# A change to a kernel

A Trainium2 kernel in raw Bass. Each change is traced through the code before it is run; then its result is given, and at the end why.

## The inputs

From the reference program:

~~~python
kernel_name = 'mk_xattn_seq_d4_seqx_r8_47b00c'
~~~

The reference program's inputs, by name, type and shape:

~~~text
x: float32 [16, 56, 256]
ctx_1024: float32 [16, 1500, 128]
pos_1xS: int32 [1, 56]
mask_BxS2_bk0: bool [16, 1500]
mask_BxS_ik0: int32 [16, 56]
L0_xattn_W_mem: float32 [256, 128]
L0_xattn_W_gate: float32 [256, 512]
L0_xattn_b_gate: float32 [256]
L0_xattn_norm_w: float32 [256]
L1_xattn_ln_q_g: float32 [256]
L1_xattn_ln_q_b: float32 [256]
L1_xattn_Wq: float32 [256, 1024]
L1_xattn_Wkv: float32 [128, 2048]
L1_xattn_Wo: float32 [1024, 256]
L1_xattn_attn_gate: float32 [1]
L1_xattn_ln_ff_g: float32 [256]
L1_xattn_ln_ff_b: float32 [256]
L1_xattn_W1: float32 [256, 1024]
L1_xattn_W2: float32 [1024, 256]
L1_xattn_ff_gate: float32 [1]
L2_xattn_ln_in_w: float32 [256]
L2_xattn_ln_post_attn_w: float32 [256]
L2_xattn_ln_post_cross_w: float32 [256]
L2_xattn_v_qkv: float32 [256, 768]
L2_xattn_l_qkv: float32 [256, 768]
L2_xattn_v_dense: float32 [256, 256]
L2_xattn_l_dense: float32 [256, 256]
L2_xattn_cq_w: float32 [256, 128]
L2_xattn_ckv_w: float32 [128, 256]
L2_xattn_cdense_w: float32 [128, 256]
L2_xattn_v_gate: float32 [256, 688]
L2_xattn_v_up: float32 [256, 688]
L2_xattn_v_down: float32 [688, 256]
L2_xattn_l_gate: float32 [256, 688]
L2_xattn_l_up: float32 [256, 688]
L2_xattn_l_down: float32 [688, 256]
L3_xattn_ln_q_g: float32 [256]
L3_xattn_ln_q_b: float32 [256]
L3_xattn_Wq: float32 [256, 1024]
L3_xattn_Wkv: float32 [128, 2048]
L3_xattn_Wo: float32 [1024, 256]
L3_xattn_attn_gate: float32 [1]
L3_xattn_ln_ff_g: float32 [256]
L3_xattn_ln_ff_b: float32 [256]
L3_xattn_W1: float32 [256, 1024]
L3_xattn_W2: float32 [1024, 256]
L3_xattn_ff_gate: float32 [1]
~~~

## The kernel

This version passes the check below. Parts that the changes do not touch are left out, as marked.

~~~python
import numpy as np
import concourse.bass as bass
from concourse import mybir
from concourse.alu_op_type import AluOpType as ALU
from contextlib import ExitStack
F32 = mybir.dt.float32
F32R = mybir.dt.float32r
BF16 = mybir.dt.bfloat16
U8 = mybir.dt.uint8
I32 = mybir.dt.int32
ACT = mybir.ActivationFunctionType
AX = mybir.AxisListType
B, S, D, C, KEYS = 16, 56, 256, 128, 1500
PAD = 64
NT = B * PAD // 128
HEADS = 16
HQ = HEADS * S
RT = HQ // 128
KP, KT = 125, 12
CH = 3
CHK = KEYS // CH
DH = 64
INNER = HEADS * DH
FF = 4 * D
HD2, CHD = 16, 8
II = 688
IT = [(i, min(128, II - i)) for i in range(0, II, 128)]
VECTORS = [f"L{l}_{n}" for l in (1, 3) for n in ("ln_q_g", "ln_q_b", "ln_ff_g", "ln_ff_b")] + [
    "L2_ln_in_w", "L2_ln_post_attn_w", "L2_ln_post_cross_w"]
BIG = 3.3895313892515355e38
# ... lines 31 to 38 stand in the diff
        self.sem, self.n = sem, 0
    def step(self, by=1):
        self.n += by
        return self.sem, self.n
class Passed:
    def __init__(self, e):
        self.e, self.most = e, {}
    def wait_ge(self, sem, value):
        if value > self.most.get(sem.name, 0):
            self.most[sem.name] = value
            self.e.wait_ge(sem, value)
# ... lines 50 to 58 left out
def tokens(arr, k, half):
    return arr[:, k, :].rearrange("p (b q) -> p b q", b=B)[:, HALF * half:HALF * half + HALF, 0:S]
def real(ap):
    return ap.rearrange("p (b q) -> p b q", q=S)
def build(nc, io, out):
    with ExitStack() as ctx:
        def sem(name):
            return ctx.enter_context(nc.semaphore(name))
        def sbuf(name, width, dt=F32, scope=ctx):
            return scope.enter_context(nc.sbuf_tensor(name, [128, width], dt))[:, :]
        psum = [ctx.enter_context(nc.psum_tensor(f"bank{i}", [128, 512], F32)) for i in range(8)]
# ... lines 70 to 77 stand in the diff
        vecs = sbuf("vectors", 2 * len(VECTORS))
        gates = sbuf("gates", 4)
        mv = sbuf("stats", NT * 6).rearrange("p (t s) -> p t s", t=NT)
        mean_var = sbuf("mean_var", NT * 2).rearrange("p (t s) -> p t s", t=NT)
        st = sbuf("row_stats", 8 * NT).rearrange("p (a t) -> p a t", t=NT)
        expert = sbuf("expert", 2 * NT).rearrange("p (a t) -> p a t", t=NT)
        rope = sbuf("rope", 2 * HD2)
        causal = sbuf("causal", S)
        head8 = sbuf("head8", HEADS)
        head16 = sbuf("head16", 8)
        mx = sbuf("row_max", 4 * 8).rearrange("p (a c) -> p a c", a=4)
        self_st = sbuf("self_stats", 2 * 3 * 16).rearrange("p (i k c) -> p i k c", i=2, k=3)
        dense = ExitStack()
        XT = sbuf("x_T", 4 * B * PAD, scope=dense).rearrange("p (k n) -> p k n", k=4)
        A = sbuf("area", 12 * B * PAD, scope=dense)
        W = sbuf("weights", 10240, scope=dense)
        small = sbuf("small", 640, scope=dense)
        dense.close()
# ... lines 96 to 107 stand in the diff
        def vec(name, k):
            c = 2 * VECTORS.index(name) + k
            return vecs[:, c:c + 1]
        def head_queries(half, h):
            return QO[:, HALF * half:HALF * half + HALF, S * h:S * h + S]
        l0_p_T = [A[:, i * 3072:(i + 1) * 3072].rearrange("p (k c) -> p k c", k=KT) for i in range(2)]
        l0_scores = [A[:, 6144 + i * KEYS:6144 + (i + 1) * KEYS] for i in range(2)]
        l0_zeros = A[:, 9144:9144 + KEYS]
        L0W = W[:, 8192:10240]
        w_mem = L0W[:, 0:2 * C].rearrange("p (k c) -> p k c", k=2)
# ... lines 118 to 121 left out
        x0T = XT[:, 0:2, :].rearrange("p k (b q) -> p k b q", b=B)
        kt0 = [QO_flat[:, i * KEYS:(i + 1) * KEYS] for i in range(4)]
        kn0 = [QO_flat[:, 4 * KEYS + i * KT * C:4 * KEYS + (i + 1) * KT * C] for i in range(4)]
        at0 = 4 * KEYS + 4 * KT * C
        q0T_flat = QO_flat[:, at0:at0 + B * PAD]
        q0T = q0T_flat.rearrange("p (b q) -> p b q", b=B)
        mcT = QO_flat[:, at0 + B * PAD:at0 + 2 * B * PAD]
        mc_nat = A[:, 0:2048].rearrange("p (t d) -> p t d", t=NT)
        fused = A[:, 2048:4096].rearrange("p (t d) -> p t d", t=NT)
        junk = A[:, 4096:4352]
        XN = A[:, 8192:12288].rearrange("p (k t d) -> p k t d", k=2, t=NT)
        g_wq, g_wkT = w3(0, 2, INNER), w3(2048, 8, C)
        g_wo, g_w1, g_w2 = w3(4096, 8, D), w3(6144, 2, FF), w3(8192, 8, D)
        qT = A[:, 0:8 * B * S].rearrange("p (j n) -> p j n", j=8)
        aoT = A[:, 0:8 * B * PAD].rearrange("p (j n) -> p j n", j=8)
# ... lines 137 to 141 left out
        wcq, wckT, wcv, wcd = w3(8960, 2, C), W[:, 9216:9344], value_w[:, 0:C], value_w[:, C:C + D]
# ... lines 143 to 155 left out
        cqT = A[:, 0:B * S]
        WM = A[:, 1024:3072].rearrange("p (h c) -> p h c", h=HEADS)
        CV_flat = A[:, 0:HEADS * (C + CHD)]
        CV = A[:, 0:HEADS * C].rearrange("p (h c) -> p h c", h=HEADS)
        cx_flat = A[:, 3072:3072 + B * PAD]
        cxT = cx_flat.rearrange("p (k n) -> p k n", k=1)
        HT = A.rearrange("p (x n) -> p x n", x=12)
        s_join = sem("s_join")
        s_w = {n: sem(f"s_w_{n}") for n in ("l0", "l0b", "l1a", "l1b", "l2q", "l2t", "l2a", "l2b", "l3a", "l3b")}
        s_const, s_out = sem("s_const"), sem("s_out")
        s_zeroed = sem("s_zeroed")
        s_made, s_emptied_act, s_emptied_dve = sem("s_made"), sem("s_emptied_act"), sem("s_emptied_dve")
        prod = Products(s_made, {"act": s_emptied_act, "dve": s_emptied_dve})
# ... lines 169 to 181 stand in the diff
        s_types = sem("s_types")
        s_flags, s_rope, s_rot, s_rot_sum = sem("s_flags"), sem("s_rope"), sem("s_rotated"), sem("s_rotated_sum")
        s_sq, s_ssc, s_s1, s_se = (sem(f"s_self_{n}") for n in ("q", "scores", "shifted", "exp"))
        s_s2, s_stp, s_scp, s_scx, s_sco = (
            sem(f"s_self_{n}") for n in ("normed", "transposed", "copied", "sums", "out"))
        s_ctx, s_wm, s_cv, s_silu = sem("s_ctx_split"), sem("s_wm"), sem("s_cv"), sem("s_silu")
        def join(e, on, n):
            e.drain().then_inc(s_join, 1)
            on.wait_ge(s_join, ENGINES * n)
# ... lines 191 to 196 left out
        class Norm:
            def __init__(self, kind, masked, first=None):
                self.kind, self.masked = kind, masked
                self.g = self.bias = None
                if first is None:
                    self.bn = [stat_steps.step() for _ in range(NT)] if kind == "layer" else None
                    self.stat = [stat_steps.step() for _ in range(NT)]
# ... lines 204 to 206 left out
                self.mask = [row_steps.step() for _ in range(2)] if masked else []
                self.rows = [[row_steps.step() for _ in range(NT)]]
                if masked:
                    self.rows.append([row_act_steps.step() for _ in range(NT)])
                self.parts = {}
            def transposes(self, who):
                for m in range(2 if self.masked else 1):
                    for h in range(2):
                        for k in range(2):
                            self.parts[m, h, k] = prod.take(who)
# ... lines 217 to 221 left out
        q0_prod = [prod.take(either()) for _ in range(2)]
# ... lines 223 to 271 left out
        J = {"q0": 1, "l0": 2, "fused": 3, "l1q": 4, "l1": 5, "l1ff": 6, "flags": 7, "qkv": 8, "self": 9,
             "l2q": 10, "l2": 11, "l2post": 12, "mlp": 13, "l3q": 14, "l3": 15, "l3ff": 16}
# ... lines 274 to 286 left out
        def dve_rows(e, on, n):
            on.wait_ge(*n.stat[NT - 1])
            src, eps, scale = ((mean_var[:, :, 1], 1e-5, 1.0) if n.kind == "layer"
                               else (st[:, 3, :], 1e-6, 1.0 / D))
            e.tensor_scalar(st[:, 0, :], src, scale, eps, ALU.mult, ALU.add).then_inc(s_row, 1)
# ... lines 292 to 294 left out
            if n.masked:
                for m in range(2):
                    e.tensor_tensor(st[:, 4 + m, :], st[:, 2, :], expert[:, m, :], ALU.mult).then_inc(s_row, 1)
                on.wait_ge(*n.mask[0])
# ... lines 299 to 306 left out
        def dve_norm_out(e, on, n):
            for (m, h, k), i in n.parts.items():
                on.wait_ge(*prod.made[i])
                e.tensor_scalar(XT[:, 2 * m + k, 512 * h:512 * h + 512], bank(i)[:, :], vec(n.g, k), None,
                                ALU.mult).then_inc(s_emptied_dve, 1)
# ... lines 312 to 314 left out
        def act_masked_rows(e, on, n):
            on.wait_ge(*n.mask[1])
# ... lines 317 to 326 left out
        def dve_stats(e, on, n, t):
# ... lines 328 to 331 left out
            else:
                e.tensor_tensor_reduce(
                    out=XN[:, 1, t, :], in0=X[:, t, :], in1=X[:, t, :], scale=1.0, scalar=0.0,
                    op0=ALU.mult, op1=ALU.add, accum_out=st[:, 3, t:t + 1]).then_inc(s_stat, 1)
# ... lines 336 to 347 left out
        def empty(e, on, i, me, dst, src, scale):
# ... lines 349 to 351 left out
            if me == "act":
                e.activation(dst, src, ACT.Copy, scale=scale).then_inc(s_emptied_act, 1)
            else:
                e.tensor_scalar(dst, src, scale, None, ALU.mult).then_inc(s_emptied_dve, 1)
# ... lines 356 to 373 left out
        ctx_rows = io["ctx"].rearrange("b (p k) c -> b p (k c)", p=KP)
        def sp_l0_keysT(e, on):
            for b in range(B):
                if b >= 4:
                    on.wait_ge(s_sc, 3 * ((b - 4) // 2 + 1))
                e.dma_start(kt0[b % 4], io["ctxT"][b]).then_inc(s_l0_kt[b % 4], 16)
        def act_l0_keys(e, on, u):
            for b in (2 * u, 2 * u + 1):
                if u >= 2:
                    on.wait_ge(s_pv, u - 1)
                for lo, hi in ((0, 112), (112, KP)):
                    e.dma_start(kn0[b % 4][lo:hi, :], ctx_rows[b, lo:hi, :]).then_inc(s_l0_kn[b % 4], 16)
        def pe_l0(e, on):
            for s in range(L0U + 2):
# ... lines 388 to 396 left out
                if s >= 2:
# ... lines 398 to 400 left out
                    on.wait_ge(s_ov, u - 1)
# ... lines 402 to 409 left out
                    x.then_inc(s_pv, 1)
# ... lines 411 to 423 left out
        def l0_evacuate(e, on, u, c, done):
            on.wait_ge(s_tr, 3 * u + c + 1)
            on.wait_ge(s_pv, u - 1)
            dst = l0_p_T[u % 2][0:KP, 4 * c:4 * c + 4, 0:128]
            src = psum[3 + c][0:KP, :].rearrange("p (k r) -> p k r", k=4)
# ... lines 429 to 444 left out
        def dve_l0(e, on):
            for s in range(L0U + 2):
                if s < L0U:
                    for c in range(CH):
# ... lines 449 to 451 left out
                        e.tensor_tensor_reduce(
                            out=l0_scores[s % 2][:, c * CHK:(c + 1) * CHK], in0=psum[c][:, 0:CHK],
                            in1=l0_zeros[:, c * CHK:(c + 1) * CHK], scale=1.0, scalar=-BIG,
                            op0=ALU.add, op1=ALU.max, accum_out=mx[:, s % 2, c:c + 1]).then_inc(s_mx, 1)
# ... lines 456 to 458 left out
                if s >= 2:
                    u = s - 2
                    on.wait_ge(s_pv, u + 1)
                    e.tensor_copy(mcT[:, 128 * u:128 * u + 128], psum[6 + u % 2][:, 0:128]).then_inc(s_ov, 1)
                if s < L0U:
# ... lines 464 to 466 left out
                    e.tensor_scalar(l0_scores[s % 2], l0_scores[s % 2], mx[:, s % 2, 5:6], None,
                                    ALU.mult).then_inc(s_l0_norm, 1)
# ... lines 469 to 473 left out
        def sp_l0_gate(e, on):
            on.wait_ge(s_join, ENGINES * J["l0"])
            w = s_w["l0b"]
            e.dma_start(w_memT, io["W_memT"]).then_inc(w, 16)
            e.dma_start(w_gateT, io["W_gateT"].rearrange("(k p) n -> p k n", p=128)).then_inc(w, 16)
            e.dma_start(b_gate, io["b_gate"].to_broadcast([128, D])).then_inc(w, 16)
            e.dma_start(norm_w, io["norm_w"].to_broadcast([128, D])).then_inc(w, 16)
            e.dma_start(X, io["x"]).then_inc(w, 16)
            e.dma_start(vecs, io["vectors"]).then_inc(s_const, 16)
            e.dma_start(gates, io["gates"].to_broadcast([128, 4])).then_inc(s_const, 16)
# ... lines 484 to 501 left out
        def act_l0_gate(e, on):
# ... lines 503 to 506 left out
            for t, i in enumerate(gate_prod):
                on.wait_ge(*prod.emptied[i])
                e.activation(fused[:, t, :], fused[:, t, :], ACT.Sigmoid).then_inc(s_sig, 1)
            act_root(e, on, l0_var)
            join(e, on, J["fused"])
        def pool_l0_gate(e, on):
            on.wait_ge(s_w["l0b"], 80)
            for t in range(NT):
                on.wait_ge(*prod.emptied[mc_prod[t]])
                on.wait_ge(s_sig, t + 1)
                e.tensor_tensor(fused[:, t, :], fused[:, t, :], mc_nat[:, t, :], ALU.mult).then_inc(s_fuse, 1)
                on.wait_ge(s_fuse, 2 * t + 1)
                e.tensor_tensor(fused[:, t, :], fused[:, t, :], X[:, t, :], ALU.add).then_inc(s_fuse, 1)
            join(e, on, J["fused"])
        def dve_l0_gate(e, on):
# ... lines 522 to 524 left out
            def square_sums(t):
# ... lines 526 to 528 left out
                e.tensor_tensor_reduce(
                    out=junk, in0=fused[:, t, :], in1=fused[:, t, :], scale=1.0, scalar=0.0,
                    op0=ALU.mult, op1=ALU.add, accum_out=st[:, 3, t:t + 1]).then_inc(s_stat, 1)
            for t, i in enumerate(gate_prod):
                on.wait_ge(*prod.made[i])
                e.tensor_tensor(fused[:, t, :], bank(i)[:, 0:D], b_gate, ALU.add).then_inc(s_emptied_dve, 1)
# ... lines 535 to 538 left out
            e.tensor_scalar(st[:, 0, :], st[:, 3, :], 1.0 / D, 1e-6, ALU.mult, ALU.add).then_inc(s_row, 1)
# ... lines 540 to 542 left out
            for t in range(NT):
                e.scalar_tensor_tensor(X[:, t, :], fused[:, t, :], st[:, 2, t:t + 1], norm_w, ALU.mult,
                                       ALU.mult).then_inc(s_row, 1)
# ... lines 546 to 548 left out
        def sp_gated_a(e, on, l):
            w = s_w[f"l{l}a"]
            e.dma_start(g_wq, io[f"L{l}_Wq"].rearrange("(k p) n -> p k n", p=128)).then_inc(w, 16)
            e.dma_start(g_wkT, io[f"L{l}_WkT"].rearrange("(k p) n -> p k n", p=128)).then_inc(w, 16)
            e.dma_start(value_w, io[f"L{l}_Wkv"][:, INNER:2 * INNER]).then_inc(w, 16)
        def sp_gated_b(e, on, l):
            w = s_w[f"l{l}b"]
            e.dma_start(g_wo, io[f"L{l}_Wo"].rearrange("(k p) n -> p k n", p=128)).then_inc(w, 16)
            e.dma_start(g_w1, io[f"L{l}_W1"].rearrange("(k p) n -> p k n", p=128)).then_inc(w, 16)
            e.dma_start(g_w2, io[f"L{l}_W2"].rearrange("(k p) n -> p k n", p=128)).then_inc(w, 16)
# ... lines 559 to 600 left out
        class Cross:
            def __init__(self, n, masked):
                self.n, self.masked = n, masked
                self.u0, self.g0, self.b0 = n * U, n * G, n * B
                self.masks = sum(1 for x in (True, False, True)[:n] if x) * B
                self.zeros = sum(1 for x in (True, False, True)[:n] if not x)
            def scores(self, u, c):
                return s_sc, 3 * (L0U + self.u0 + u) + c + 1
# ... lines 609 to 618 left out
            def high(self, u, c):
                return s_eh, 3 * (self.u0 + u) + c + 1
            def low(self, u, c):
                return s_el, 3 * (self.u0 + u) + c + 1
            def spread(self, g):
                return s_sp, self.g0 + g + 1
            def inverse(self, g):
# ... lines 626 to 639 stand in the diff
                return s_mb, self.masks + self.zeros + (b if self.masked else 0) + 1
            def first(self, k):
                return s_fl, 7 * self.n + k + 1
            def first_high(self, k):
                return s_fh, 7 * self.n + k + 1
            def keysT(self, b, c):
                return s_kt, 2 * (self.n * (B - 1) * CH + (b - 1) * CH + c + 1)
            def keys(self, b, c):
                return s_kn, 2 * (self.n * (B - 1) * CH + (b - 1) * CH + c + 1)
            def q(self, g):
# ... lines 650 to 684 stand in the diff
                    on.wait_ge(*layers[x.n - 1].mask(B - 1))
                else:
                    on.wait_ge(*layers[0].mask(B - 1))
# ... lines 688 to 698 stand in the diff
                    if u:
                        on.wait_ge(*x.maxima(u - 1, c))
                    cols = slice(c * CHK, (c + 1) * CHK)
                    for n, (i, j) in enumerate(((0, 0), (0, 1), (1, 0))):
                        m = e.matmul(psum[c][:, 0:CHK], QSs[i][g % 2][:, lo:lo + 128],
                                     KTs[j][b % 2][:, cols], start=(n == 0), stop=(n == 2))
# ... lines 705 to 720 stand in the diff
                on.wait_ge(*x.exp(u))
                for c in range(CH):
                    if u:
                        on.wait_ge(*x.low(u - 1, c))
                    for k in range(4):
                        m = e.transpose(psum[3 + c][0:KP, 128 * k:128 * k + 128],
                                        SB[u % 2][:, (4 * c + k) * KP:(4 * c + k + 1) * KP], ident)
                    m.then_inc(s_tr, 1)
            def spread(g):
                us = units_of(g)
                if g >= 2:
                    on.wait_ge(*x.o_out(g - 2))
                for i, u in enumerate(us):
                    on.wait_ge(*x.recip(u))
# ... lines 735 to 741 stand in the diff
                    sums(g, part, of)
                if 1 <= s <= U:
                    transposes(s - 1)
                    if units_of(group_of(s - 1))[-1] == s - 1:
                        spread(group_of(s - 1))
        def act_cross(e, on, x):
            def first_high(k, dst, src, sem, value):
                on.wait_ge(sem, value)
# ... lines 750 to 767 stand in the diff
                        on.wait_ge(*x.transposed(u, c))
                        e.copy(PTs[0][g % 2][0:KP, 4 * c:4 * c + 4, lo:lo + 128],
                               psum[3 + c][0:KP, :].rearrange("p (k r) -> p k r", k=4)).then_inc(s_eh, 1)
                    if units_of(g)[-1] == u:
                        n = 128 * len(units_of(g))
                        on.wait_ge(*x.spread(g))
                        if g >= 2:
                            on.wait_ge(*x.o_out(g - 2))
                        e.copy(inverse[g % 2][:, 0:n], psum[6 + g % 2][:, 0:n]).then_inc(s_in, 1)
                if s < U:
                    on.wait_ge(*x.negmax(s))
                    e.activation(SB[s % 2], SB[s % 2], ACT.Exp, bias=mx[:, s % 4, 3:4],
                                 accum_out=mx[:, s % 4, 4:5]).then_inc(s_ex, 1)
        def dve_cross(e, on, x):
            def first_low(k, dst, src, high):
                on.wait_ge(*x.first_high(k))
# ... lines 784 to 796 stand in the diff
                on.wait_ge(*x.mask(b))
                if u >= 2:
                    on.wait_ge(*x.transposed(u - 2, 2))
                    on.wait_ge(*x.exp(u - 2))
                for c in range(CH):
                    on.wait_ge(*x.scores(u, c))
                    e.tensor_tensor_reduce(
                        out=SB[u % 2][:, c * CHK:(c + 1) * CHK], in0=psum[c][:, 0:CHK],
                        in1=mb[:, c * CHK:(c + 1) * CHK], scale=1.0, scalar=-BIG,
                        op0=ALU.add, op1=ALU.max, accum_out=mx[:, u % 4, c:c + 1]).then_inc(s_mx, 1)
                on.wait_ge(*x.maxima(u, 2))
                e.tensor_reduce(mx[:, u % 4, 3:4], mx[:, u % 4, 0:3], AX.X, ALU.max, negate=True).then_inc(s_nx, 1)
            def o_out(g):
# ... lines 810 to 826 stand in the diff
                if 0 <= u < U:
                    on.wait_ge(*x.exp(u))
                    if u >= 4:
                        on.wait_ge(*x.spread(group_of(u - 4)))
                    e.reciprocal(mx[:, u % 4, 5:6], mx[:, u % 4, 4:5]).then_inc(s_rc, 1)
                for g, part, of in work_of(s):
                    if part == of - 1:
# ... lines 834 to 844 stand in the diff
        def pool_cross(e, on, x):
            def cut(high, low, src, sem, value, moving=False):
                if moving:
                    e.tensor_copy(high, src).then_inc(sem, 1)
                else:
                    e.tensor_scalar(high, src, 1.0, 1.0, ALU.mult, ALU.mult).then_inc(sem, 1)
                on.wait_ge(sem, value - 1)
                e.tensor_tensor(low, src, high.bitcast(F32), ALU.subtract).then_inc(sem, 1)
            def keysT(b, c):
                cols = slice(c * CHK, (c + 1) * CHK)
# ... lines 855 to 867 stand in the diff
                if g >= 2:
                    on.wait_ge(*x.scores(units_of(g - 2)[-1], 2))
                cut(QSs[0][g % 2][:, 0:n], QSs[1][g % 2][:, 0:n], QO[:, g // NG, lo:lo + n], *x.q(g), moving=True)
            def mask(b):
                on.wait_ge(*x.mask_loaded(b))
                if b >= 2:
                    on.wait_ge(*x.maxima((b - 1) * RT - 1, 2))
                e.tensor_scalar(MB[b % 2], mask_raw, -1.0, BIG, ALU.add, ALU.mult).then_inc(s_mb, 1)
            if not x.masked:
                e.memset(MB[0], 0.0).then_inc(s_mb, 1)
            else:
# ... lines 879 to 891 stand in the diff
            wb = s_w[f"l{g.l}b"]
            for (j, half), i in g.value.items():
                bank_free(on, i)
                for hh in range(2):
                    h = 2 * j + hh
                    x = e.matmul(bank(i)[64 * hh:64 * hh + 64, 0:HALF * S], value_w[:, DH * h:DH * h + DH],
                                 head_queries(half, h), start=True, stop=True)
# ... lines 899 to 903 left out
            for t, i in enumerate(g.wo):
# ... lines 905 to 918 left out
            for t, i in enumerate(g.down):
# ... lines 920 to 943 left out
        def pool_zero_pads(e, k):
            e.memset(A.rearrange("p (x q) -> p x q", q=PAD)[:, 0:k * B, S:PAD], 0.0).then_inc(s_zeroed, 1)
# ... lines 946 to 949 left out
        def sp_experts(e, on):
            for m, n in enumerate("vl"):
                e.dma_start(wqkv[:, 2 * m:2 * m + 2, :],
                            io[f"L2_{n}_qkv"].rearrange("(k p) n -> p k n", p=128)).then_inc(s_w["l2q"], 16)
                e.dma_start(wden[:, 2 * m:2 * m + 2, :],
                            io[f"L2_{n}_dense"].rearrange("(k p) n -> p k n", p=128)).then_inc(s_w["l2q"], 16)
            e.dma_start(types, io["types"]).then_inc(s_types, 16)
            e.dma_start(pos[0:S, :], io["pos"].to_broadcast([S, S])).then_inc(s_types, 16)
            e.dma_start(table[0:S, :], io["rope"]).then_inc(s_types, 16)
            e.dma_start(tidx[0:S, :], io["index"]).then_inc(s_types, 16)
            e.dma_start(head16, io["head16"]).then_inc(s_types, 16)
            e.dma_start(head8, io["head8"]).then_inc(s_types, 16)
            e.dma_start(causal, io["causal"]).then_inc(s_types, 16)
        def sp_l2a(e, on):
            on.wait_ge(s_join, ENGINES * J["l1ff"])
            w = s_w["l2a"]
            e.dma_start(wcq, io["L2_cq_w"].rearrange("(k p) n -> p k n", p=128)).then_inc(w, 16)
            e.dma_start(wckT, io["L2_ckT"]).then_inc(w, 16)
            e.dma_start(wcv, io["L2_ckv_w"][:, C:2 * C]).then_inc(w, 16)
            e.dma_start(wcd, io["L2_cdense_w"]).then_inc(w, 16)
        def dve_flags(e, on):
# ... lines 971 to 973 left out
            e.tensor_tensor(expert[:, 0, :], st[:, 6, :], st[:, 7, :], ALU.mult).then_inc(s_flags, 1)
# ... lines 975 to 999 left out
        def pe_qkv(e, on):
            pe_transposes(e, on, in_norm)
            norm_out(on, in_norm)
            on.wait_ge(s_w["l2q"], 64)
# ... lines 1004 to 1034 left out
        def dve_qkv(e, on):
# ... lines 1036 to 1038 left out
            for t in range(NT):
# ... lines 1040 to 1044 left out
                e.tensor_tensor(rotA[t % 2].rearrange("p (h c) -> p h c", c=HD2), qk, cb, ALU.mult).then_inc(s_rot, 1)
# ... lines 1046 to 1053 left out
        def pool_qkv(e, on):
            for t in range(NT):
                on.wait_ge(s_rot, 2 * t + 2)
                on.wait_ge(*prod.emptied[qk_prod[t]])
                e.tensor_tensor(rotA[t % 2], rotA[t % 2], rotB[t % 2], ALU.add).then_inc(s_rot_sum, 1)
            join(e, on, J["qkv"])
        def pe_self(e, on):
            def scores(i):
                on.wait_ge(s_sq, 4 * i + 4)
                on.wait_ge(s_s1, 4 * (i - 2) + 2)
                for b in range(2):
                    for j in range(8):
                        x = e.matmul(
                            psum[6 * (i % 2) + b][:, 64 * j:64 * j + S],
                            QB[i % 2][:, b, j // 4, 2 * (j % 4):2 * (j % 4) + 2, :].rearrange("p h q -> p (h q)"),
                            QKT[:, 2 + j // 4, 128 * i + 64 * b:128 * i + 64 * b + S], start=True, stop=True)
                x.then_inc(s_ssc, 1)
# ... lines 1071 to 1077 left out
            def sums(i):
                on.wait_ge(s_scp, 2 * i + 2)
                on.wait_ge(s_sco, 2 * i)
                for b in range(2):
                    for h in range(HEADS):
                        x = e.matmul(psum[4 + b][64 * b:64 * b + 64, HD2 * h:HD2 * h + HD2],
                                     ST[64 * b:64 * b + S, h // 2, 64 * (h % 2):64 * (h % 2) + 64],
                                     V[64 * b:64 * b + S, i, HD2 * h:HD2 * h + HD2], start=True, stop=True)
                x.then_inc(s_scx, 1)
# ... lines 1087 to 1097 left out
        def pool_self(e, on):
            for i in range(NT):
                on.wait_ge(s_ssc, i - 1)
                for b in range(2):
                    for k in range(2):
                        e.tensor_tensor(
# ... lines 1104 to 1106 left out
                            ALU.mult).then_inc(s_sq, 1)
# ... lines 1108 to 1112 left out
        def dve_self(e, on):
            def shift(i):
# ... lines 1115 to 1117 left out
                for b in range(2):
                    e.tensor_tensor(
# ... lines 1120 to 1122 left out
                        ALU.add).then_inc(s_s1, 1)
# ... lines 1124 to 1127 left out
            def normalise(i):
                rows = SS[i % 2][:, :, :, 0:S]
                on.wait_ge(s_se, i + 1)
                e.tensor_reduce(self_stat(i, 1), rows, AX.X, ALU.add).then_inc(s_s2, 1)
# ... lines 1132 to 1134 left out
                e.tensor_tensor(rows, rows, self_spread(self_stat(i, 2)), ALU.mult).then_inc(s_s2, 1)
# ... lines 1136 to 1141 left out
        def act_self(e, on):
            def copies(i):
                on.wait_ge(s_stp, i + 1)
                on.wait_ge(s_scx, i)
                for n in range(2):
                    e.copy(ST[:, 4 * n:4 * n + 4, :],
                           psum[2 + n][:, :].rearrange("p (j r) -> p j r", j=4)).then_inc(s_scp, 1)
            def outputs(i):
                on.wait_ge(s_scx, i + 1)
                for b in range(2):
                    e.copy(CN[64 * b:64 * b + 64, i, :], psum[4 + b][64 * b:64 * b + 64, 0:D]).then_inc(s_sco, 1)
# ... lines 1153 to 1193 left out
        def dve_l2q(e, on):
            for m in range(2):
                for t in range(NT):
                    e.tensor_scalar(XN[:, m, t, :], CN[:, t, :], expert[:, m, t:t + 1], None,
                                    ALU.mult).then_inc(s_ctx, 1)
# ... lines 1199 to 1205 left out
            e.tensor_tensor(
                WM, wckT.rearrange("p (o c) -> p o c", o=1).to_broadcast([128, HEADS, C]),
                head8.rearrange("p (h o) -> p h o", o=1).to_broadcast([128, HEADS, C]), ALU.mult).then_inc(s_wm, 1)
# ... lines 1209 to 1221 left out
        def sp_l2b(e, on):
            on.wait_ge(s_join, ENGINES * J["l2"])
            w = s_w["l2b"]
            for m, x in enumerate("vl"):
                for n, name in enumerate(("gate", "up")):
                    at = 4 * m + 2 * n
                    e.dma_start(wgu[:, at:at + 2, :],
                                io[f"L2_{x}_{name}"].rearrange("(k p) n -> p k n", p=128)).then_inc(w, 16)
                e.dma_start(wdown[:, 6 * m:6 * m + 5, :],
                            io[f"L2_{x}_down"][0:640, :].rearrange("(k p) n -> p k n", p=128)).then_inc(w, 16)
                e.dma_start(wdown[0:II - 640, 6 * m + 5, :], io[f"L2_{x}_down"][640:II, :]).then_inc(w, 16)
# ... lines 1233 to 1270 left out
        def pe_mlp(e, on):
# ... lines 1272 to 1284 left out
            for t, i in enumerate(dn_prod):
                bank_free(on, i)
                last = len(IT) - 1
                for m in range(2):
                    for n, (_, rows) in enumerate(IT):
# ... lines 1290 to 1294 left out
        def act_mlp(e, on):
            for m in range(2):
                for n, (i0, rows) in enumerate(IT):
# ... lines 1298 to 1303 left out
        def dve_mlp(e, on):
            for m in range(2):
                for n, (i0, rows) in enumerate(IT):
                    for half in range(2):
# ... lines 1308 to 1311 left out
                        e.tensor_tensor(dst, real(bank(i)[0:rows, 0:HALF * S]), dst,
                                        ALU.mult).then_inc(s_emptied_dve, 1)
            dve_residual(e, on, dn_prod, None, g3.q_norm)
            join(e, on, J["mlp"])
        def sync(e):
            on = Passed(e)
            w = s_w["l0"]
            e.dma_start(w_mem, io["W_mem"].rearrange("(k p) c -> p k c", p=128)).then_inc(w, 16)
            e.dma_start(XT[:, 0:2, :], io["xT"]).then_inc(w, 16)
            e.dma_start(ident, io["ident"]).then_inc(w, 16)
# ... lines 1322 to 1328 stand in the diff
            sp_experts(e, on)
            sp_l2a(e, on)
            sp_cross(e, on, layers[1])
            sp_l2b(e, on)
            on.wait_ge(*prod.made[gu_prod["up", 1, len(IT) - 1, 1]])
            sp_gated_a(e, on, 3)
            sp_cross(e, on, layers[2])
            on.wait_ge(s_join, ENGINES * J["l3"])
            sp_gated_b(e, on, 3)
            on.wait_ge(s_join, ENGINES * J["l3ff"])
# ... lines 1339 to 1341 left out
        def tensor(e):
# ... lines 1343 to 1347 left out
            pe_cross(e, on, layers[0])
# ... lines 1349 to 1354 left out
            pe_cross(e, on, layers[1])
# ... lines 1356 to 1359 left out
            pe_cross(e, on, layers[2])
# ... lines 1361 to 1435 left out
def kernel(**inputs):
# ... lines 1437 to 1439 left out
    key_order = np.arange(KEYS).reshape(KP, KT).T.reshape(-1)
    pad_T = np.zeros((D, B, PAD), np.float32)
    pad_T[:, :, :S] = g["x"].transpose(2, 0, 1)
    types = np.zeros((B, 2, PAD), np.int32)
# ... lines 1444 to 1448 left out
    part = np.arange(128)
    a = {
        "x": natural(g["x"]),
        "xT": np.ascontiguousarray(pad_T.reshape(2, 128, B * PAD).swapaxes(0, 1)),
        "ctx": g["ctx_1024"],
        "ctxT": np.ascontiguousarray(g["ctx_1024"][:, key_order].transpose(0, 2, 1)),
        "mask": np.ascontiguousarray(g["mask_BxS2_bk0"][:, key_order]),
# ... lines 1456 to 1460 left out
        "vectors": np.ascontiguousarray(np.concatenate(
            [g[n.replace("_", "_xattn_", 1)].reshape(2, 128).T for n in VECTORS], axis=1)),
# ... lines 1463 to 1467 left out
        "index": np.arange(S, dtype=np.float32).reshape(S, 1),
        "head16": ((part[:, None] // HD2 == np.arange(8)) * HD2 ** -0.5).astype(np.float32),
        "head8": (part[:, None] // CHD == np.arange(HEADS)).astype(np.float32),
        "causal": np.where(np.arange(S) <= part[:, None] % PAD, 0.0, -BIG).astype(np.float32),
        "L2_ckT": np.ascontiguousarray(g["L2_xattn_ckv_w"][:, :C].T),
    }
    for l in (1, 3):
        for n in ("Wq", "Wkv", "Wo", "W1", "W2"):
            a[f"L{l}_{n}"] = g[f"L{l}_xattn_{n}"]
        a[f"L{l}_WkT"] = np.ascontiguousarray(g[f"L{l}_xattn_Wkv"][:, :INNER].T)
# ... lines 1478 to 1484 stand in the diff
    build(nc, io, out)
    r = run_bass_kernel_spmd(nc, [{f"in_{n}": v for n, v in a.items()}], core_ids=[0])
    o = r.results[0]["out"]
    return np.ascontiguousarray(o.transpose(2, 0, 1, 3).reshape(B, S, D))
~~~

## The check

Each version is built for the chip and then run in the instruction-level simulator with its race detector on. The run must end, and the outputs must be finite and agree with the reference within bounds. A version can fail by a data race, a semaphore race, a deadlock, NaN or inf, wrong values, a read of memory that it has not written, or a refusal by the build. The simulator fills memory that was never written with NaN and refuses most reads of bytes that still belong to an earlier tile.

## Change 1, to the kernel above

~~~diff
--- before.py
+++ after.py
@@ -31,8 +31,10 @@
 HALF = B // 2
 L0U = B // 2
 U = B * RT
-NG = (RT + 1) // 2
+GROUPS = ((0, 2), (2, 2), (4, 3))
+NG = len(GROUPS)
 G = B * NG
+WIDE = 128 * max(n for _, n in GROUPS)
 ENGINES = 4
 class Steps:
     def __init__(self, sem):
@@ -70,8 +72,6 @@
         X = sbuf("x_nat", NT * D).rearrange("p (t d) -> p t d", t=NT)
         QO_flat = sbuf("q_and_o", B * HQ)
         QO = QO_flat.rearrange("p (b r) -> p b r", b=B)
-        kt_raw = sbuf("ctx_T", KEYS)
-        kn_raw = sbuf("ctx_nat", KT * C)
         mask_raw = sbuf("mask_bytes", KEYS, U8)
         value_w = sbuf("value_weights", INNER)
         ident = sbuf("ident", 128)
@@ -96,12 +96,17 @@
         att = ExitStack()
         def parts(name, width):
             return [[sbuf(f"{name}_{part}{i}", width, F32R, scope=att) for i in range(2)]
-                    for part in ("high", "low")]
-        KTs, KNs, QSs = parts("keys_T", KEYS), parts("keys_nat", KT * C), parts("q_stage", 256)
-        PTs = [[x.rearrange("p (k c) -> p k c", k=KT) for x in both] for both in parts("p_T", KT * 256)]
+                    for part in ("low", "high")][::-1]
+        staging = ExitStack()
+        kt_raw = [sbuf(f"ctx_T{i}", KEYS, scope=staging) for i in range(2)]
+        kn_at = [sbuf(f"at_keys_T_high{i}", KEYS, scope=staging) for i in range(2)]
+        kn_raw = [sbuf(f"ctx_nat{i}", KT * C, scope=staging) for i in range(2)]
+        staging.close()
+        KTs, KNs, QSs = parts("keys_T", KEYS), parts("keys_nat", KT * C), parts("q_stage", WIDE)
+        PTs = [[x.rearrange("p (k c) -> p k c", k=KT) for x in both] for both in parts("p_T", KT * WIDE)]
         SB = [sbuf(f"scores{i}", KEYS, scope=att) for i in range(2)]
         MB = [sbuf(f"mask{i}", KEYS, BF16, scope=att) for i in range(2)]
-        inverse = [sbuf(f"inverse{i}", 256, scope=att) for i in range(2)]
+        inverse = [sbuf(f"inverse{i}", WIDE, scope=att) for i in range(2)]
         att.close()
         def w3(lo, k, n):
             return W[:, lo:lo + k * n].rearrange("p (k n) -> p k n", k=k)
@@ -169,13 +174,15 @@
         s_l0_kt = [sem(f"s_l0_keysT{i}") for i in range(4)]
         s_l0_kn = [sem(f"s_l0_keys{i}") for i in range(4)]
         s_l0_norm, s_l0_ea, s_l0_ed = sem("s_l0_normed"), sem("s_l0_evac_act"), sem("s_l0_evac_dve")
-        s_ktl, s_knl, s_ml = sem("s_keysT_loaded"), sem("s_keys_loaded"), sem("s_mask_loaded")
+        s_ktl = [sem(f"s_keysT_loaded{i}") for i in range(2)]
+        s_knl = [sem(f"s_keys_loaded{i}") for i in range(2)]
+        s_ml = sem("s_mask_loaded")
         s_kt, s_kn, s_mb, s_q = sem("s_keysT_cut"), sem("s_keys_cut"), sem("s_mask"), sem("s_q_cut")
         s_fh, s_fl = sem("s_first_high"), sem("s_first_low")
         s_sc, s_mx, s_nx = sem("s_scores"), sem("s_max"), sem("s_negmax")
         s_ex, s_rc = sem("s_exp"), sem("s_recip")
         s_tr, s_eh, s_el = sem("s_transposed"), sem("s_high"), sem("s_low")
-        s_pv, s_os, s_ov = sem("s_sums"), sem("s_o_sum"), sem("s_o_out")
+        s_pv, s_ov = sem("s_sums"), sem("s_o_out")
         s_sp, s_in = sem("s_spread"), sem("s_inverse")
         s_gates, s_sig, s_fuse = sem("s_gates"), sem("s_sigmoid"), sem("s_fuse")
         s_stat, s_row, s_root, s_row_act = sem("s_stats"), sem("s_rows"), sem("s_root"), sem("s_rows_act")
@@ -626,14 +633,12 @@
                 return s_in, self.g0 + g + 1
             def sums(self, g):
                 return s_pv, L0U + self.g0 + g + 1
-            def o_sum(self, b, part):
-                return s_os, 2 * (self.b0 + b) + part + 1
             def o_out(self, g):
                 return s_ov, L0U + self.g0 + g + 1
             def keysT_loaded(self, b):
-                return s_ktl, 16 * (self.b0 + b + 1)
+                return s_ktl[b % 2], 16 * (self.b0 // 2 + b // 2 + 1)
             def keys_loaded(self, b):
-                return s_knl, 32 * (self.b0 + b + 1)
+                return s_knl[b % 2], 32 * (self.b0 // 2 + b // 2 + 1)
             def mask_loaded(self, b):
                 return s_ml, 16 * (self.masks + b + 1)
             def mask(self, b):
@@ -650,35 +655,34 @@
                 return s_q, 2 * (self.n * (G - 1) + g)
         layers = [Cross(0, True), Cross(1, False), Cross(2, True)]
         def units_of(g):
-            b, x = g // NG, g % NG
-            return [b * RT + j for j in (2 * x, 2 * x + 1) if j < RT]
+            first, n = GROUPS[g % NG]
+            return [g // NG * RT + first + j for j in range(n)]
         def group_of(u):
-            return u // RT * NG + (u % RT) // 2
+            return u // RT * NG + sum(1 for first, _ in GROUPS[1:] if u % RT >= first)
+        def column(u):
+            return 128 * (u - units_of(group_of(u))[0])
         def work_of(s):
-            for b in range(max(0, (s - 3) // RT - 1), B):
-                for g in range(b * NG, b * NG + NG):
-                    us = units_of(g)
-                    for n, u in enumerate(us):
-                        if u + 3 == s:
-                            yield g, n, len(us)
+            if 0 <= s - 4 < U:
+                us = units_of(group_of(s - 4))
+                yield group_of(s - 4), us.index(s - 4), len(us)
         FIRST_KT, FIRST_Q, FIRST_KN = (0, 2, 3), 1, (4, 5, 6)
         def sp_cross(e, on, x):
             def keysT(b):
-                if b:
-                    for c in range(CH):
-                        on.wait_ge(*(x.first(FIRST_KT[c]) if b == 1 else x.keysT(b - 1, c)))
-                e.dma_start(kt_raw, io["ctxT"][b]).then_inc(s_ktl, 16)
+                if b >= 2:
+                    on.wait_ge(*x.scores((b - 1) * RT - 1, 2))
+                e.dma_start(kt_raw[b % 2], io["ctxT"][b]).then_inc(s_ktl[b % 2], 16)
             def keys(b):
-                if b:
-                    on.wait_ge(*(x.first(FIRST_KN[2]) if b == 1 else x.keys(b - 1, 2)))
+                if b >= 2:
+                    on.wait_ge(*x.sums((b - 1) * NG - 1))
                 for lo, hi in ((0, 112), (112, KP)):
-                    e.dma_start(kn_raw[lo:hi, :], ctx_rows[b, lo:hi, :]).then_inc(s_knl, 16)
+                    e.dma_start(kn_raw[b % 2][lo:hi, :], ctx_rows[b, lo:hi, :]).then_inc(s_knl[b % 2], 16)
             def mask(b):
                 if x.masked:
                     if b:
                         on.wait_ge(*x.mask(b - 1))
                     e.dma_start(mask_raw, io["mask"][b:b + 1, :].to_broadcast([128, KEYS])).then_inc(s_ml, 16)
             if x.n:
+                on.wait_ge(s_join, ENGINES * J["l3q" if x.n == len(layers) - 1 else "l2q"])
                 on.wait_ge(*layers[x.n - 1].keysT(B - 1, 2))
                 on.wait_ge(*layers[x.n - 1].keys(B - 1, 2))
                 if layers[x.n - 1].masked:
@@ -688,11 +692,11 @@
             keysT(0), keys(0), mask(0)
             keysT(1), mask(1), keys(1)
             for b in range(2, B):
-                keysT(b), keys(b), mask(b)
+                mask(b), keysT(b), keys(b)
         def pe_cross(e, on, x):
             def scores(u):
                 g, b = group_of(u), u // RT
-                lo = 128 * ((u % RT) % 2)
+                lo = column(u)
                 on.wait_ge(*(x.q(g) if g else x.first(FIRST_Q)))
                 for c in range(CH):
                     on.wait_ge(*(x.keysT(b, c) if b else x.first(FIRST_KT[c])))
@@ -705,16 +709,16 @@
                     m.then_inc(s_sc, 1)
             def sums(g, part, of):
                 us, b = units_of(g), g // NG
-                steps = ((0, 0), (0, 1), (1, 0)) if len(us) == 2 else ((0, 0), (1, 0))
+                cols_g = slice(0, 128 * len(us))
                 on.wait_ge(*x.inverse(g))
                 for k in range(KT * part // of, KT * (part + 1) // of):
                     cols = slice(k * C, (k + 1) * C)
                     on.wait_ge(*(x.keys(b, k // 4) if b else x.first(FIRST_KN[k // 4])))
                     on.wait_ge(*x.low(us[-1], k // 4))
-                    for n, (i, j) in enumerate(steps):
-                        m = e.matmul(psum[6 + g % 2][:, 0:256], KNs[i][b % 2][0:KP, cols],
-                                     PTs[j][g % 2][0:KP, k, :], start=(k == 0 and n == 0),
-                                     stop=(k == KT - 1 and n == len(steps) - 1))
+                    for n, (i, j) in enumerate(((0, 0), (0, 1), (1, 0))):
+                        m = e.matmul(psum[6 + g % 2][:, cols_g], KNs[i][b % 2][0:KP, cols],
+                                     PTs[j][g % 2][0:KP, k, cols_g], start=(k == 0 and n == 0),
+                                     stop=(k == KT - 1 and n == 2))
                 if part == of - 1:
                     m.then_inc(s_pv, 1)
             def transposes(u):
@@ -735,7 +739,7 @@
                     m = e.transpose(psum[6 + g % 2][:, 128 * i:128 * i + 128],
                                     mx[:, u % 4, 5:6].to_broadcast([128, 128]), ident)
                 m.then_inc(s_sp, 1)
-            for s in range(U + 3):
+            for s in range(U + 4):
                 if s < U:
                     scores(s)
                 for g, part, of in work_of(s):
@@ -750,18 +754,19 @@
                 e.copy(dst, src).then_inc(s_fh, 1)
             def keysT(c):
                 cols = slice(c * CHK, (c + 1) * CHK)
-                first_high(FIRST_KT[c], KTs[0][0][:, cols], kt_raw[:, cols], *x.keysT_loaded(0))
+                first_high(FIRST_KT[c], KTs[0][0][:, cols], kt_raw[0][:, cols], *x.keysT_loaded(0))
             keysT(0)
-            e.copy(QSs[0][0], QO[:, 0, 0:256]).then_inc(s_fh, 1)
+            e.copy(QSs[0][0][:, 0:256], QO[:, 0, 0:256]).then_inc(s_fh, 1)
             keysT(1), keysT(2)
             for c in range(CH):
                 cols = slice(4 * c * C, 4 * (c + 1) * C)
-                first_high(FIRST_KN[c], KNs[0][0][0:KP, cols], kn_raw[0:KP, cols], *x.keys_loaded(0))
+                first_high(FIRST_KN[c], KNs[0][0][0:KP, cols], kn_raw[0][0:KP, cols],
+                           *x.keys_loaded(0))
             for s in range(U + 1):
                 u = s - 1
                 if u >= 0:
                     g = group_of(u)
-                    lo = 128 * ((u % RT) % 2)
+                    lo = column(u)
                     if g >= 2:
                         on.wait_ge(*x.sums(g - 2))
                     for c in range(CH):
@@ -784,13 +789,14 @@
                 e.tensor_tensor(dst, src, high.bitcast(F32), ALU.subtract).then_inc(s_fl, 1)
             def keysT(c):
                 cols = slice(c * CHK, (c + 1) * CHK)
-                first_low(FIRST_KT[c], KTs[1][0][:, cols], kt_raw[:, cols], KTs[0][0][:, cols])
+                first_low(FIRST_KT[c], KTs[1][0][:, cols], kt_raw[0][:, cols], KTs[0][0][:, cols])
             keysT(0)
-            first_low(FIRST_Q, QSs[1][0], QO[:, 0, 0:256], QSs[0][0])
+            first_low(FIRST_Q, QSs[1][0][:, 0:256], QO[:, 0, 0:256], QSs[0][0][:, 0:256])
             keysT(1), keysT(2)
             for c in range(CH):
                 cols = slice(4 * c * C, 4 * (c + 1) * C)
-                first_low(FIRST_KN[c], KNs[1][0][0:KP, cols], kn_raw[0:KP, cols], KNs[0][0][0:KP, cols])
+                first_low(FIRST_KN[c], KNs[1][0][0:KP, cols], kn_raw[0][0:KP, cols],
+                          KNs[0][0][0:KP, cols])
             def maxima(u):
                 b = u // RT
                 mb = MB[b % 2] if x.masked else MB[0]
@@ -810,17 +816,10 @@
                 us, b = units_of(g), g // NG
                 lo, n = 128 * (us[0] % RT), 128 * len(us)
                 acc = psum[6 + g % 2]
-                src = acc[:, 0:n]
                 on.wait_ge(*x.sums(g))
-                if len(us) == 1:
-                    src = inverse[g % 2][:, 128:256]
-                    e.tensor_copy(src, acc[:, 128:256]).then_inc(s_os, 1)
-                    on.wait_ge(*x.o_sum(b, 0))
-                    e.tensor_tensor(src, acc[:, 0:128], src, ALU.add).then_inc(s_os, 1)
-                    on.wait_ge(*x.o_sum(b, 1))
                 on.wait_ge(*x.inverse(g))
-                e.tensor_tensor(QO[:, b, lo:lo + n], src, inverse[g % 2][:, 0:n], ALU.mult).then_inc(s_ov, 1)
-            for s in range(U + 3):
+                e.tensor_tensor(QO[:, b, lo:lo + n], acc[:, 0:n], inverse[g % 2][:, 0:n], ALU.mult).then_inc(s_ov, 1)
+            for s in range(U + 4):
                 if s < U:
                     maxima(s)
                 u = s - 1
@@ -834,11 +833,10 @@
                         o_out(g)
                 if 0 <= u < U:
                     g = group_of(u)
-                    lo = 128 * ((u % RT) % 2)
+                    lo = column(u)
                     for c in range(CH):
                         high = PTs[0][g % 2][0:KP, 4 * c:4 * c + 4, lo:lo + 128]
-                        low = (PTs[1][g % 2][0:KP, 4 * c:4 * c + 4, lo:lo + 128] if len(units_of(g)) == 2
-                               else PTs[0][g % 2][0:KP, 4 * c:4 * c + 4, 128:256])
+                        low = PTs[1][g % 2][0:KP, 4 * c:4 * c + 4, lo:lo + 128]
                         on.wait_ge(*x.high(u, c))
                         e.tensor_tensor(low, psum[3 + c][0:KP, :].rearrange("p (k r) -> p k r", k=4),
                                         high.bitcast(F32), ALU.subtract).then_inc(s_el, 1)
@@ -855,13 +853,15 @@
                 on.wait_ge(*x.keysT_loaded(b))
                 if b >= 2:
                     on.wait_ge(*x.scores((b - 1) * RT - 1, 2))
-                cut(KTs[0][b % 2][:, cols], KTs[1][b % 2][:, cols], kt_raw[:, cols], *x.keysT(b, c))
+                cut(KTs[0][b % 2][:, cols], KTs[1][b % 2][:, cols], kt_raw[b % 2][:, cols],
+                    *x.keysT(b, c))
             def keys(b, c):
                 cols = slice(4 * c * C, 4 * (c + 1) * C)
                 on.wait_ge(*x.keys_loaded(b))
                 if b >= 2:
                     on.wait_ge(*x.sums((b - 1) * NG - 1))
-                cut(KNs[0][b % 2][0:KP, cols], KNs[1][b % 2][0:KP, cols], kn_raw[0:KP, cols], *x.keys(b, c))
+                cut(KNs[0][b % 2][0:KP, cols], KNs[1][b % 2][0:KP, cols], kn_raw[b % 2][0:KP, cols],
+                    *x.keys(b, c))
             def q(g):
                 us = units_of(g)
                 lo, n = 128 * (us[0] % RT), 128 * len(us)
@@ -879,13 +879,13 @@
                 mask(0)
             for s in range(U):
                 b, j = s // RT, s % RT
-                if j % 2 == 0 and group_of(s) + 1 < G:
+                if column(s) == 0 and group_of(s) + 1 < G:
                     q(group_of(s) + 1)
                 if b + 1 < B:
-                    if j < CH:
-                        keysT(b + 1, j)
-                    elif j < 2 * CH:
-                        keys(b + 1, j - CH)
+                    if 0 < j <= CH:
+                        keysT(b + 1, j - 1)
+                    elif j > CH:
+                        keys(b + 1, j - CH - 1)
                     elif x.masked:
                         mask(b + 1)
         def pe_gated(e, on, g, after):
@@ -1322,7 +1322,7 @@
             sp_l0_keysT(e, on)
             sp_l0_gate(e, on)
             sp_gated_a(e, on, 1)
-            on.wait_ge(s_join, ENGINES * J["fused"])
+            on.wait_ge(s_join, ENGINES * J["l1q"])
             sp_cross(e, on, layers[0])
             on.wait_ge(s_join, ENGINES * J["l1"])
             sp_gated_b(e, on, 1)
@@ -1478,7 +1478,7 @@
     for n in ("v_qkv", "l_qkv", "v_dense", "l_dense", "cq_w", "ckv_w", "cdense_w", "v_gate", "v_up",
               "v_down", "l_gate", "l_up", "l_down"):
         a[f"L2_{n}"] = g[f"L2_xattn_{n}"]
-    nc = bacc.Bacc("TRN2", target_bir_lowering=False, num_devices=1)
+    nc = bacc.Bacc("TRN2", target_bir_lowering=False, num_devices=1, dynamic_dma_scratch_size=1024)
     io = {n: nc.dram_tensor(f"in_{n}", v.shape, mybir.dt.from_np(v.dtype), kind="ExternalInput").ap()
           for n, v in a.items()}
     out = nc.dram_tensor("out", (2, S, NT, D), F32, kind="ExternalOutput").ap()
~~~

### Trace

1. The hunks, in the diff's order.
- `GROUPS`, `NG` (4 to 3), `G` (48), `WIDE` (384).
- `kt_raw`, `kn_raw` leave their own SBUF space.
- `parts` allocates low before high. A `staging` scope is allocated and closed before the parts, and QS, PT and `inverse` widen to 384.
- `s_ktl`, `s_knl` become pairs; `s_os` and `o_sum` go, with new loaded counts.
- `units_of`, `group_of`, `column`, `work_of` (lag 4); `sp_cross` gets new waits, a join wait and a new order.
- PE: `lo`, three-step `sums`, `cols_g`, range U+4.
- ACT and DVE: first cuts, `lo`, simplified `o_out`, `low`, range U+4.
- Pool: raw pair, moved slots for keys and mask.
- `sync`: join "l1q" in place of "fused". Bacc: `dynamic_dma_scratch_size=1024`.

2. Space, in fp32 words per partition. Outside the scope: X 2048, QO 14336, mask bytes 375, value_w 1024, ident 128, small tensors 22+4+48+16+64+16+32+56+16+8+32+96 = 410; sum 18321. The `att` scope: KT 6000, KN 6144, QS 4·384 = 1536, PT 4·4608 = 18432, SB 3000, MB 1500, inverse 768; sum 37380. `dense` is smaller at 27264. Total 55701 words = 222804 B. Trn2 has 229376 B, and the Trainium skill's SBUF page takes 16 KiB for descriptor scratch, which would leave 212992 and not fit. With 1024 B of scratch, 228352 remain: 5548 B spare, more than rounding about 50 tensors to 32 B costs. The visible DMAs are issued from SP and ACT, and the skill puts that scratch to SWDGE only. The meaning of the argument as bytes per partition is the natural reading but is not printed.

3. Aliases. `att` holds nothing when `staging` opens, so both start at one address. Staging: ctx_T0, ctx_T1, two of 1500, ctx_nat0, ctx_nat1. Att: keys_T_low0, low1, high0, high1, then keys_nat_low0, low1. Widths agree one by one, so `kt_raw[i]` is `KTs[1][i]` and `kn_raw[i]` is `KNs[1][i]`. `[::-1]` restores index 0 = high.

4. Does the in-place cut destroy its source early? Pool writes `high` from `src`, then `on.wait_ge(sem, value - 1)`, then `e.tensor_tensor(low, src, high.bitcast(F32), ALU.subtract)` with `low` equal to `src` element for element. The high read is complete before the overwrite, and each chunk has its own columns. For b = 0, ACT makes high and DVE waits `x.first_high(k)`. PE reads low only after `x.keysT`, `x.keys` or `x.first`. The F32R bytes PE reads are written by the cut, not left from the DMA.

5. Does a load overwrite a low part still in use? `keysT(2)` waits `scores(RT-1, 2)`, unit 6, the last of batch 0. `keysT(15)` waits unit 97, the last of batch 13. `keys(2)` waits `sums(2)`, the last group of batch 0; `keys(15)` waits `sums(41)`, the last of batch 13. Pool's cuts, and for batch 0 those of ACT and DVE, precede those matmuls, so the DMA is ordered after every reader.

6. The first two loads now land on dense memory. For layer 0, SP waits join 4·4 = 16 ("l1q"); for layers 1 and 2, "l2q" (40) and "l3q" (56). Each `join` drains an engine before its increment. Could SP block what those joins need? `sp_gated_a(1)` is ahead of the wait, `sp_l2a` ahead of layer 1, `sp_gated_a(3)` ahead of layer 2; `sp_l2b` follows only "l2". No cycle appears.

7. Load semaphores. Batch 0 and batch 1 use different semaphores. Batch 2k needs 16·(8n+k+1) on its semaphore, and 32·(8n+k+1) for the two halves of keys. The next increment on the same semaphore comes after the batch two back was consumed, so the DMA page's warning about two in-flight transfers on one count does not apply except to the two halves, which are awaited together at 32.

8. Group arithmetic. Batch 0: g0 = units 0,1; g1 = 2,3; g2 = 4,5,6; g3 = 7,8. `group_of(6)` = 2 and `column(6)` = 256. `q(2)` reads QO columns 512:896, width 384. Bank output 0:384 is 1536 B, inside one 2 KiB bank. For three units k runs 0–3, 4–7, 8–11; for two 0–5, 6–11. All twelve are covered, with start only at k = 0, n = 0. The first cut's 0:256 matches the two units of g0.

9. Is lag 4 enough? For g2 (4,5,6): transposes(6) and spread(2) are at PE step 7, and sums(2) starts at step 8 and ends at step 10. Low(6) on DVE is step 7; inverse(2) on ACT is step 7. They precede. Last unit 111 has its sums at step 115, within range(U+4).

10. Banks 6 and 7. spread(2) waits `o_out(0)`: sums(0) ends at step 5, DVE's o_out(0) is step 5, spread(2) step 7. spread(4), units 9,10, is at step 11 and waits o_out(2) at step 10. `sums` waits `x.inverse(g)`, so ACT has read the bank before PE overwrites it. `o_out` has one PSUM input. Dropping `s_os` removes only the fold it ordered.

11. PT reuse. ACT's high(u) for g = 4, u = 9, ACT step 10, waits sums(2), issued at PE step 10 before transposes(9). PE's sums need inverse(2) and low(6), both earlier. Tight, but closed. DVE's low follows `x.high`, which carries the same order. QS: q(g) waits the scores of g−2; q(3) at Pool s = 4 waits unit 3, ready before unit 7.

12. The ring `mx[:, u % 4]` with a three-unit group: recip(8) waits spread(group_of(4)) = spread(2), issued at PE step 7 needing recip(6). No cycle; units 4, 5 and 6 use slots 0, 1, 2.

13. Pool schedule: j = 0 mask(b+1), j = 1–3 keysT, j = 4–6 keys. mask(2) at s = 7 waits maxima(6), the last user of MB[0]. Its load waits only mask(1), made at s = 0. keys(2) at s = 11 needs sums(2), PE step 10; q for units 9,10 is issued at s = 7 and for 11–13 at s = 9, so PE can reach it. SP's `mask(3)` follows keys(2) and is needed at s = 14. No cycle. s_kt, s_kn and s_mb totals are unchanged.

14. Weighing: the riskiest access is the raw load into the low buffers, closed by `x.scores((b - 1) * RT - 1, 2)`, `x.sums((b - 1) * NG - 1)` and the join wait. The residue is the builder's treatment of the reduced scratch. The forecast is a pass.

Verdict before the run: it passes the check (chance of passing: 84 in 100).

### Result

The version passed the check. It also gave the right result on a Trainium2 chip.

## Why change 1 passed

A near version deadlocked:

~~~text
DeadlockException: Deadlock detected!
simulate(): machine quiescent with 19 timeline(s) still parked — deadlock:
  core 0 I-103: parked on SemWait { wait: SyncWait { sync_type: semaphore, id: 147, ant_name: Some("s_sums"), wait_mode: sem_ge_imm, wait_value: Some(11), wait_reg: None }, receive_overhead_ns: 0 }
  core 0 I-2422: parked on SemWait { wait: SyncWait { sync_type: semaphore, id: 144, ant_name: Some("s_transposed"), wait_mode: sem_ge_imm, wait_value: Some(43), wait_reg: None }, receive_overhead_ns: 8 }
[cut]
~~~

From that version to this one:

~~~diff
--- before.py
+++ after.py
@@ -663,7 +663,7 @@
             return 128 * (u - units_of(group_of(u))[0])
         def work_of(s):
-            if 0 <= s - 3 < U:
-                us = units_of(group_of(s - 3))
-                yield group_of(s - 3), us.index(s - 3), len(us)
+            if 0 <= s - 4 < U:
+                us = units_of(group_of(s - 4))
+                yield group_of(s - 4), us.index(s - 4), len(us)
         FIRST_KT, FIRST_Q, FIRST_KN = (0, 2, 3), 1, (4, 5, 6)
         def sp_cross(e, on, x):
@@ -740,5 +740,5 @@
                                     mx[:, u % 4, 5:6].to_broadcast([128, 128]), ident)
                 m.then_inc(s_sp, 1)
-            for s in range(U + 3):
+            for s in range(U + 4):
                 if s < U:
                     scores(s)
@@ -820,5 +820,5 @@
                 on.wait_ge(*x.inverse(g))
                 e.tensor_tensor(QO[:, b, lo:lo + n], acc[:, 0:n], inverse[g % 2][:, 0:n], ALU.mult).then_inc(s_ov, 1)
-            for s in range(U + 3):
+            for s in range(U + 4):
                 if s < U:
                     maxima(s)
~~~

The easiest place to break was the new three-unit group. `GROUPS` makes g = 2 units 4, 5 and 6. `sums` waits `x.inverse(g)` and `x.low(us[-1], k // 4)` before even its first part, so it needs the group's last unit, 6.

The tensor queue issues `scores(s)`, then the sums from `work_of(s)`, then `transposes(s - 1)` and `spread`. With `s - 4`, unit 4's part starts at s = 8, after transposes(6) and spread(2) at s = 7. The line `if 0 <= s - 4 < U:` keeps that, and `range(U + 4)` lets unit 111's part run at s = 115.

The near version had `s - 3`: the part came at s = 7, ahead of transposes(6) on the same queue. It waited for an inverse and a low part that only those transposes could lead to. A two-unit group survives lag 3, because its last transposes come one step earlier.

The message fits. `s_sums` at 11 is L0U + 2 + 1, group 2; the parked I-103 is likely the load `keys(2)`. `s_transposed` at 43 fits 24 + 3·6 + 1, unit 6's first chunk, likely the ACT copy; that count's method is left out.

The rule comes from the code: instructions behind a blocked wait on one queue cannot satisfy it.

The trace in hindsight. Step 9 decided it: transposes(6) and spread(2) at step 7, sums(2) from step 8 to 10.

Step 8 is false in "Batch 0: g0 = units 0,1; g1 = 2,3; g2 = 4,5,6; g3 = 7,8": RT is 7, so batch 0 ends at unit 6 and g3 belongs to batch 1. Step 2 is false in "about 50 tensors": 17 outside the scope and 22 in `att` make 39.

The doubt over `dynamic_dma_scratch_size=1024` rested on a guess about the builder; the pass settles that the kernel builds, and the separate chip run that it gives the right result there.

To carry over. When a pipelined group of units grows from two to three, recheck the lag between a unit's production and its first use: a wait on the group's last unit must be issued after that unit's own transposes on the same queue.
